# A change to a kernel

A Trainium2 kernel in raw Bass. Each change is traced through the code before it is run; then its result is given, and at the end why.

## The inputs

From the reference program:

~~~python
kernel_name = 'mk_seq_postln_d2_jaxref_r8_347a53'
~~~

The reference program's inputs, by name, type and shape:

~~~text
L0_attn_x: float32 [16, 256, 128]
L0_attn_ln1_g: float32 [128]
L0_attn_ln1_b: float32 [128]
L0_attn_w_qkv: float32 [128, 384]
L0_attn_b_qkv: float32 [384]
L0_attn_w_out: float32 [128, 128]
L0_attn_b_out: float32 [128]
L0_attn_ln2_g: float32 [128]
L0_attn_ln2_b: float32 [128]
L0_attn_w1: float32 [128, 512]
L0_attn_b1: float32 [512]
L0_attn_w2: float32 [512, 128]
L0_attn_b2: float32 [128]
L0_ffn_gate_weight: float32 [8, 128]
L0_ffn_w1: float32 [8, 512, 128]
L0_ffn_b1: float32 [8, 512]
L0_ffn_w2: float32 [8, 128, 512]
L0_ffn_b2: float32 [8, 128]
L1_attn_Wq: float32 [128, 128]
L1_attn_Wk: float32 [128, 128]
L1_attn_Wv: float32 [128, 128]
L1_attn_Wo: float32 [128, 128]
L1_attn_bo: float32 [128]
L1_ffn_gate_w: float32 [128, 8]
L1_ffn_w1: float32 [8, 128, 512]
L1_ffn_b1: float32 [8, 512]
L1_ffn_w2: float32 [8, 512, 128]
L1_ffn_b2: float32 [8, 128]
~~~

## The kernel

This version passes the check below. Parts that the changes do not touch are left out, as marked.

~~~python
import concourse.bass as bass
from concourse import mybir
from contextlib import ExitStack
P = 128
NB, TB, C = 16, 256, 128
T = NB * TB
NT = T // P
H, HD = 16, 8
BK = 64
E, F = 8, 512
FB = F // P
CT = 512
NC_ = T // CT
EPS = 1e-5
NEG = -1e30
KEEP_FROM = 4 * 128 * 6
ALU = mybir.AluOpType
ACT = mybir.ActivationFunctionType
AX = mybir.AxisListType
F32 = mybir.dt.float32
F32R = mybir.dt.float32r
F16 = mybir.dt.float16
# ... lines 23 to 25 left out
class Tally:
    def __init__(self, eng, sem, per, b):
        self.eng, self.sem, self.per, self.b, self.n = eng, sem, per, b, 0
    def inc(self, ins):
        ins.then_inc(self.sem, 1)
        self.n += 1
    def wait(self):
        self.eng.wait_ge(self.sem, self.b * self.per + self.n)
    def link(self, ins):
        self.inc(ins)
        self.wait()
class Turn:
    def __init__(self, i, off):
        self.n, self.p, self.half = i * 2 + off, off % 2, i + off // 2
        self.first = isinstance(i, int) and i * 2 + off < 1
        self.early = isinstance(i, int) and i * 2 + off < 2
def wait(eng, sem, value):
    if isinstance(value, int) and value <= 0:
        return
    eng.wait_ge(sem, value)
def settle(eng, passed):
    eng.sem_inc(passed, 1)
class Mem:
    def __init__(self, nc, ctx, tag):
        self.nc, self.ctx, self.tag, self.sems = nc, ctx, tag, []
        ctx.callback(self.clear)
    def clear(self):
        if self.sems:
            self.nc.clear_and_free_semaphores(self.sems)
            self.nc.all_engine_barrier()
    def sb(self, name, shape, dt=F32):
        return self.ctx.enter_context(self.nc.sbuf_tensor(f"{self.tag}__{name}", shape, dt))
    def ps(self, name, shape, dt=F32):
        return self.ctx.enter_context(self.nc.psum_tensor(f"{self.tag}__{name}", shape, dt))
    def sem(self, name):
        self.sems.append(self.nc.alloc_semaphore(f"{self.tag}__{name}"))
        return self.sems[-1]
PACKS = {
# ... lines 64 to 71 left out
def numbers(shape):
    n = 1
    for v in shape:
        n *= v
    return n
# ... lines 77 to 89 left out
class Split:
    def __init__(self, m, keep, w1, w2):
        n = w1.shape[1]
        size = min(n, 2048)
        self.stage = m.sb("stage", [P, 2, size])
        self.landed = [m.sem("landed0"), m.sem("landed1")]
        self.high_done, self.low_done = m.sem("split_high"), m.sem("split_low")
        self.parts = []
        for src, high, low in ((w1, keep["w1h"], keep["w1l"]), (w2, keep["w2h"], keep["w2l"])):
            for c in range(n // size):
                s = slice(c * size, (c + 1) * size)
                self.parts.append((src[:, s], high[:, s], low[:, s]))
    def load(self, sp):
        for c, (src, _, _) in enumerate(self.parts):
            wait(sp, self.low_done, c - 1)
            sp.dma_start(self.stage[:, c % 2], src).then_inc(self.landed[c % 2], 16)
    def high(self, act):
        for c, (_, high, _) in enumerate(self.parts):
            act.wait_ge(self.landed[c % 2], 16 * (c // 2 + 1))
            act.activation(high, self.stage[:, c % 2], ACT.Copy).then_inc(self.high_done, 1)
    def low(self, eng):
        for c, (_, high, low) in enumerate(self.parts):
            eng.wait_ge(self.high_done, c + 1)
            eng.tensor_tensor(low, self.stage[:, c % 2], high.bitcast(F32),
                              ALU.subtract).then_inc(self.low_done, 1)
def skewed(eng, n, step):
    step(Turn(0, 0), None, None)
    step(Turn(0, 1), Turn(0, 0), None)
    with eng.Fori(0, n // 2 - 1) as i:
        for off in (1, 2):
            step(Turn(i, off + 1), Turn(i, off), Turn(i, off - 1))
    last = n // 2 - 1
    step(None, Turn(last, 1), Turn(last, 0))
    step(None, None, Turn(last, 1))
# ... lines 124 to 129 left out
def attention_0(nc, d, keep, w1, w2):
    with ExitStack() as ctx:
        m = Mem(nc, ctx, "a")
        (a32, f32), (a16, f16), (abf, bf16) = (unpacked(m, n) for n in ("a32", "a16", "abf"))
        wq, wk, wv, wo = f32["wq"], f32["wk"], f32["wv"], f32["wo"]
        cols = f32["cols"]
        spread = f16["spread"]
        ident, ident16, identb, causal = keep["ident"], f16["ident16"], bf16["identb"], bf16["causal"]
# ... lines 138 to 141 left out
        half = m.sb("half", [P, 2])
        rstd = m.sb("rstd", [P, 2])
        hn = m.sb("hn", [P, 2, C])
        hT = m.sb("hT", [P, BK + TB])
        bv = m.sb("bv", [P, 4, P])
        high = m.sb("high", [P, 2, TB], F16)
        low = m.sb("low", [P, 2, TB], F16)
        qs = [m.sb(f"qs{p}", [P, 4, TB], F16) for p in range(2)]
        ks = [m.sb(f"ks{p}", [P, 4, BK + TB], F16) for p in range(2)]
        va = [m.sb(f"va{p}", [P, 4, H, 32]) for p in range(2)]
        mx = m.sb("mx", [P, 2, 4, 4])
        mpad = m.sb("mpad", [P, 2, 4, 4, 32], F16)
        q2 = m.sb("q2", [P, 2, 4, P], F16)
        pt = m.sb("pt", [P, 4, 512])
        ots = m.sb("ots", [P, 2, 512])
        rc = m.sb("rc", [P, 2, H])
        ob = [m.sb(f"ob{p}", [P, 2, C]) for p in range(2)]
        aT = m.sb("aT", [P, TB])
        S = m.ps("S", [P, 2, 512])
        ST = m.ps("ST", [P, 2, 512])
        OT = m.ps("OT", [P, 512])
        MI = m.ps("MI", [P, 512])
        W1 = m.ps("W1", [P, 512])
        W3 = m.ps("W3", [P, 512])
        MT = MI[:, 0:256].bitcast(F16).rearrange("p (a b) -> p a b", a=4)
        loaded = m.sem("loaded")
        cleared = m.sem("cleared")
        x_first, x_rest = m.sem("x_first"), m.sem("x_rest")
        xb_done = m.sem("xb_done")
        ln = m.sem("ln")
        var_done = m.sem("var_done")
        rstd_done = m.sem("rstd_done")
        pool_ln = m.sem("pool_ln")
        passed_pool, passed_dve = m.sem("passed_pool"), m.sem("passed_dve")
# ... lines 176 to 182 left out
        mpad_done = m.sem("mpad_done")
        mi_full = m.sem("mi_full")
        mi_free = m.sem("mi_free")
        st_full = m.sem("st_full")
        exp_done = m.sem("exp_done")
        causal_done = m.sem("causal_done")
        pv_done = m.sem("pv_done")
        ot_free = m.sem("ot_free")
        norm_own = m.sem("norm_own")
        w3_full = m.sem("w3_full")
        w3_free = m.sem("w3_free")
        x1_own = m.sem("x1_own")
        x1_done = m.sem("x1_done")
        LOADS = 9
        split = Split(m, keep, w1, w2)
        def rows_landed(eng, turn):
            eng.wait_ge(x_first if isinstance(turn.n, int) and turn.n < 2 else x_rest, 16)
        def rows(turn, a):
            return x[:, ds(turn.n * 2 + a, 1), :].rearrange("p a c -> p (a c)")
        g1, s1 = cols[:, 0:1], cols[:, 1:2]
# ... lines 203 to 205 left out
        def _(sp):
            sp.dma_start(x[:, 0:4, :], d["x"][:, 0:4, :]).then_inc(x_first, 16)
            for dst, src in ((a32[:], d["a32"]), (ident[:], d["ident"]), (a16[:], d["a16"]), (abf[:], d["abf"]),
                             (bo[:], d["b_out"].to_broadcast([P, C])), (bv[:], d["b_v"]),
                             (ks[0][:, :, 0:BK], d["kpad"]), (ks[1][:, :, 0:BK], d["kpad"]),
                             (keep["gate0"][:], d["gate0"])):
                sp.dma_start(dst, src).then_inc(loaded, 16)
            sp.dma_start(x[:, 4:NT, :], d["x"][:, 4:NT, :]).then_inc(x_rest, 16)
            split.load(sp)
        @block.gpsimd
        def _(pool):
# ... lines 217 to 222 left out
            for v in va:
                pool.memset(v[:, :, :, HD:HD + 1], 1.0).then_inc(cleared, 1)
            pool.wait_ge(cleared, 3)
            pool.wait_ge(loaded, 16 * LOADS)
            def step(pre, main, post):
                for what, k in ORDER_0:
                    if what == "stats" and pre:
# ... lines 230 to 250 left out
        def _(act):
            act.wait_ge(loaded, 16 * LOADS)
            act.wait_ge(cleared, 3)
            def step(pre, main, post):
                for what, k in ORDER_0:
                    if what == "hT" and pre:
                        act.wait_ge(w1_full, pre.n * 7 + 1)
                        act.activation(hT[:, BK:BK + TB], W1[:, 0:TB], ACT.Identity, scale=g1, bias=s1).then_inc(w1_free, 1)
                    if what == "qk" and pre:
                        act.wait_ge(w1_full, pre.n * 7 + 2)
# ... lines 261 to 272 left out
                            ins = act.activation(ks[pre.p][:, 2 * k - 4:2 * k - 2, BK:BK + TB], rows2,
                                                 ACT.Identity, bias=cols[:, 5:6])
                        ins.then_inc(w1_free, 1)
                    if what == "weights" and main:
                        act.wait_ge(st_full, main.n * 8 + k + 1)
                        if not (main.first and k < 4):
                            act.wait_ge(pv_done, main.n * 8 + k - 3)
                        act.activation(pt[:, k % 4, :], ST[:, k % 2, :], ACT.Exp,
                                       scale=scale).then_inc(exp_done, 1)
                    if what == "back" and main:
                        act.wait_ge(pv_done, main.n * 8 + 4 * k + 4)
                        if not main.first:
                            act.wait_ge(mi_full, main.n * 4 - 1 + k)
                        act.activation(ots[:, k, :], OT[:], ACT.Copy).then_inc(ot_free, 1)
                    if what == "turn" and post:
                        act.wait_ge(w3_full, post.n * 2 + 1)
                        act.activation(aT[:], W3[:, 0:TB], ACT.Copy).then_inc(w3_free, 1)
            skewed(act, NB, step)
            split.high(act)
        @block.vector
        def _(dve):
            dve.wait_ge(loaded, 16 * LOADS)
            dve.wait_ge(cleared, 3)
            def step(pre, main, post):
                for what, k in ORDER_0:
                    if what == "stats" and pre:
                        rows_landed(dve, pre)
                        wait(dve, rstd_done, 0 if pre.first else pre.n)
                        t = Tally(dve, ln, 3, pre.n)
                        for a in range(2):
                            t.inc(dve.bn_stats(st[:, a, :], rows(pre, a)))
                        t.wait()
                        settle(dve, passed_dve)
                        t.inc(dve.bn_aggr(mv[:, 0, :], st[:, 0, :]))
                        dve.bn_aggr(mv[:, 1, :], st[:, 1, :]).then_inc(var_done, 1)
                    if what == "norm" and pre:
                        wait(dve, w1_full, 0 if pre.first else pre.n * 7 - 6)
                        dve.wait_ge(rstd_done, pre.n + 1)
                        dve.tensor_scalar(hn[:, 0, :], rows(pre, 0), mv[:, 0, 0:1], rstd[:, 0:1],
# ... lines 312 to 321 left out
                    if what == "windows" and pre:
                        dve.wait_ge(w1_full, pre.n * 7 + 7)
                        wait(dve, pv_done, 0 if pre.early else (pre.n - 1) * 8)
                        dve.tensor_tensor(va[pre.p][:, :, :, 0:HD],
                                          W1[:].rearrange("p (w h e) -> p w h e", w=4, h=H),
                                          bv[:].rearrange("p w (h e) -> p w h e", h=H), ALU.add).then_inc(w1_free, 1)
                    if what == "scores" and main:
                        for g in range(4):
                            u = 4 * k + g
                            dve.wait_ge(s_full, main.n * 8 + u + 1)
                            dve.tensor_reduce(mx[:, k, :, g], S[:, u % 2, :].rearrange("p (a j) -> p a j", a=4),
                                              AX.X, ALU.max).then_inc(s_free, 1)
                        dve.wait_ge(s_free, main.n * 8 + 4 * k + 4)
                        wait(dve, mi_full, 0 if main.first else main.n * 4 - 3 + k)
                        t = Tally(dve, mx_own, 2, main.n)
                        t.n = k
                        t.link(dve.tensor_copy(mpad[:, k, :, :, 24], mx[:, k]))
                        dve.tensor_tensor(mpad[:, k, :, :, 25], mx[:, k], mpad[:, k, :, :, 24],
                                          ALU.subtract).then_inc(mpad_done, 1)
                    if what == "shift" and main:
                        dve.wait_ge(mi_full, main.n * 4 + k + 1)
                        wait(dve, st_full, 0 if main.first else main.n * 8 - 4 + 4 * k)
                        dve.tensor_tensor(q2[:, k], qs[main.p][:, :, k * P:(k + 1) * P], MT,
                                          ALU.subtract).then_inc(mi_free, 1)
                    if what == "back" and main:
                        o4 = MI[:].rearrange("p (h e) -> p h e", e=32)
                        dve.wait_ge(mi_full, main.n * 4 + 3 + k)
                        t = Tally(dve, norm_own, 2, main.n)
                        t.n = k
                        t.link(dve.reciprocal(rc[:, k, :], o4[:, :, HD]))
                        ins = dve.tensor_tensor(ob[main.p][:, k, :].rearrange("p (h e) -> p h e", h=H),
                                                o4[:, :, 0:HD], rc[:, k, :, None].to_broadcast([P, H, HD]),
                                                ALU.mult)
                        ins.then_inc(mi_free, 1)
                    if what == "output" and post:
                        dve.wait_ge(w3_full, post.n * 2 + 2)
                        dve.wait_ge(xb_done, post.n + 1)
                        t = Tally(dve, x1_own, 1, post.n)
                        x1 = keep["x1"][:, ds(post.n * 2, 2), :]
                        xs = keep["xs"][:, ds(post.n * 2, 2), :]
                        t.inc(dve.tensor_tensor(x1, W3[:, 0:TB].rearrange("p (t c) -> p t c", t=2),
                                                xs, ALU.add))
                        t.wait()
                        ins = dve.tensor_tensor(xs, x1, x[:, ds(post.n * 2, 2), :], ALU.add)
                        ins.then_inc(x1_done, 1)
            skewed(dve, NB, step)
        @block.tensor
        def _(pe):
            pe.wait_ge(loaded, 16 * LOADS)
            pe.wait_ge(cleared, 3)
            def step(pre, main, post):
                def job1(k):
                    if not (pre.first and k == 0):
                        pe.wait_ge(w1_free, pre.n * 7 + k)
                for what, k in ORDER_0:
# ... lines 377 to 382 left out
                    if what == "qk" and pre:
                        job1(1)
                        pe.matmul(W1[:, 0:TB], wq[:], hT[:, BK:BK + TB], start=True, stop=True)
                        pe.matmul(W1[:, TB:2 * TB], wk[:], hT[:, BK:BK + TB], start=True,
                                  stop=True).then_inc(w1_full, 1)
                    if what == "proj" and pre:
                        job1(2 + k)
# ... lines 390 to 400 left out
                    if what == "scores" and main:
                        pe.wait_ge(w1_free, main.n * 7 + 6)
                        for g in range(4):
                            u = 4 * k + g
                            if not (main.first and u < 2):
                                pe.wait_ge(s_free, main.n * 8 + u - 1)
                            r = slice(32 * g, 32 * g + 32)
                            for v in range(2):
                                w = 2 * k + v
                                for a in range(4):
                                    ins = pe.matmul(S[BK * v:BK * v + BK, u % 2, a * P:(a + 1) * P],
                                                    qs[main.p][r, a, w * BK:(w + 1) * BK],
                                                    ks[main.p][r, a, w * BK:w * BK + P],
                                                    start=(a == 0), stop=False, skip_group_check=True)
                            ins = pe.matmul(S[:, u % 2, :], identb[:], causal[:], start=False, stop=True,
                                            skip_group_check=True)
                            ins.then_inc(s_full, 1)
                    if what == "shift" and main:
                        pe.wait_ge(mpad_done, main.n * 2 + k + 1)
                        if not (main.first and k == 0):
                            pe.wait_ge(mi_free, main.n * 4 + k)
                        for a in range(4):
                            ins = pe.transpose(MT[:, a, :], mpad[:, k, a].rearrange("p g r -> p (g r)"),
                                               ident16[:])
                        ins.then_inc(mi_full, 1)
                    if what == "weights" and main:
                        t, g = k // 4, k % 4
                        pe.wait_ge(mi_free, main.n * 4 + t + 1)
                        if not (main.first and k < 2):
                            pe.wait_ge(exp_done, main.n * 8 + k - 1)
                        r = slice(32 * g, 32 * g + 32)
                        for v in range(2):
                            for a in range(4):
                                ins = pe.matmul(ST[:, k % 2, (4 * v + a) * BK:(4 * v + a + 1) * BK],
                                                ks[main.p][r, a, (2 * t + v) * BK:(2 * t + v) * BK + P],
                                                q2[r, t, a, v * BK:(v + 1) * BK], start=True, stop=True)
                        ins.then_inc(st_full, 1)
                    if what == "values" and main:
                        t, g = k // 4, k % 4
                        if g == 0 and not (main.first and t == 0):
                            pe.wait_ge(ot_free, main.n * 2 + t)
                        if k == 0:
                            pe.wait_ge(w1_free, main.n * 7 + 7)
                        pe.wait_ge(causal_done, main.n * 8 + k + 1)
                        for v in range(2):
                            for a in range(4):
                                ins = pe.matmul(OT[32 * g:32 * g + 32, a * P + v * BK:a * P + (v + 1) * BK],
                                                va[main.p][:, 2 * t + v, 4 * a + g, :],
                                                pt[:, k % 4, (4 * v + a) * BK:(4 * v + a + 1) * BK],
                                                start=True, stop=True)
                        ins.then_inc(pv_done, 1)
                    if what == "back" and main:
                        pe.wait_ge(ot_free, main.n * 2 + k + 1)
                        pe.wait_ge(mi_free, main.n * 4 + 2 + k)
                        for a in range(4):
                            ins = pe.transpose(MI[:, a * P:(a + 1) * P], ots[:, k, a * P:(a + 1) * P], ident[:])
                        ins.then_inc(mi_full, 1)
                    if what == "turn" and post:
                        if not post.first:
                            pe.wait_ge(w3_free, post.n)
                            pe.wait_ge(x1_done, post.n)
                        pe.wait_ge(mi_free, post.n * 4 + 4)
                        for a in range(2):
                            ins = pe.transpose(W3[:, a * P:(a + 1) * P], ob[post.p][:, a, :], ident[:])
                        ins.then_inc(w3_full, 1)
                    if what == "output" and post:
                        pe.wait_ge(w3_free, post.n + 1)
                        for a in range(2):
                            ins = pe.matmul(W3[:, a * P:(a + 1) * P], aT[:, a * P:(a + 1) * P], wo[:],
                                            start=True, stop=True)
                        ins.then_inc(w3_full, 1)
            skewed(pe, NB, step)
ORDER_M = [("post0", ()), ("stats", ()), ("norm", ()), ("hidden", (0, 1)), ("hidden", (2, 3)),
           ("post1", ()), ("down", (0, 1)), ("pre", ()), ("low1", ()), ("down", (2, 3)), ("post2", ()),
           ("low0", ())]
def experts(nc, tag, keep, d, n_exp, gelu, norm_first=False, transposed=False, gates=None, out=None):
    with ExitStack() as ctx:
        m = Mem(nc, ctx, tag)
        E_ = n_exp
        b1 = m.sb("b1", [P, E_ * FB])
# ... lines 481 to 500 left out
        else:
            tmp = m.sb("tmp", [P, CT])
            G = [m.sb(f"G{p}", [P, E_, CT]) for p in range(2)]
            g8 = [m.sb(f"g8{p}", [E_, CT]) for p in range(2)]
        HB = m.ps("HB", [P, 4, CT])
        YB = m.ps("YB", [P, 2, CT])
        PB = m.ps("PB", [P, CT])
        QB = m.ps("QB", [P, CT])
# ... lines 509 to 529 left out
        ago = min(2, E_)
        def par(turn, e):
            return e % ago
        all_f = tuple(range(FB))
        order = [(what, 0, f) for what, f in ORDER_M]
        if E_ > 1:
            order = [("pre", 0, all_f)]
            for e in range(E_):
                order += [("hidden", e + 1, all_f), ("down", e, all_f)]
                if e == 0:
                    order += [("post0", 0, all_f), ("norm", 0, all_f)]
        def chunk(t, turn):
            return t[:, ds(turn.n * CT, CT)]
        def parts_of(step):
            def go(pre, main, post):
                for what, k, fs in order:
                    ahead = what in ("stats", "pre", "low0") or (what == "hidden" and k == E_)
                    t = pre if ahead else main if what in ("hidden", "down") else post
                    if t:
                        step(what, t, k % E_, fs)
            return go
# ... lines 551 to 555 left out
            def step(what, t, k, fs):
                if what == "pre" and gates is not None:
                    if not t.early:
                        sp.wait_ge(acc_done, t.n - 1)
                    src = gates[:, ds(t.n * CT, CT)]
                    sp.dma_start(g8[t.p][:], src).then_inc(g_in[t.p], 16)
                    sp.dma_start(G[t.p][:], src[None, :, :].to_broadcast([P, E_, CT])).then_inc(g_in[t.p], 16)
                if what == "norm" and out is not None:
                    sp.wait_ge(xn_done, t.n + 1)
                    sp.dma_start(out[:, ds(t.n * 4, 4), :], xn[:]).then_inc(stored, 16)
# ... lines 566 to 599 left out
        def _(act):
            act.wait_ge(loaded, 16 * len(loads))
            def step(what, t, k, fs):
                if what == "pre" and norm_first:
# ... lines 604 to 608 left out
                    act.wait_ge(qb_free, t.n + 1)
                    act.activation(chunk(keep["xh"], t), h2[:], ACT.Copy).then_inc(xh_done, 1)
                if what == "hidden":
                    j, q = t.n * E_ + k, par(t, k)
                    new = isinstance(j, int) and j < ago
                    for f in fs:
# ... lines 615 to 619 left out
                        if f % 2:
# ... lines 621 to 623 left out
                            act.activation(hh[:, q, f - 1:f + 1], hf[:, q, f - 1:f + 1],
                                           ACT.Copy).then_inc(hi_done, 1)
                if what == "down" and norm_first and fs[-1] == FB - 1:
                    act.wait_ge(y_full, t.n + 1)
                    act.activation(acc[:, t.p], YB[:, 0], ACT.Identity, bias=cols[:, 2:3]).then_inc(y_free, 1)
                if what == "post1":
                    act.wait_ge(pb_full, t.n * jobs + 2)
                    if not t.first:
                        act.wait_ge(xTl_done, t.n)
                        act.wait_ge(pb_full, t.n * jobs)
                    act.activation(xT[:], PB[:], ACT.Copy).then_inc(pb_free, 1)
                    act.wait_ge(pb_free, t.n * jobs + 2)
                    act.activation(chunk(keep["xh"], t), xT[:], ACT.Copy).then_inc(xTh_done, 1)
            skewed(act, NC_, parts_of(step))
        @block.vector
        def _(dve):
            def step(what, t, k, fs):
                x1 = lambda a: keep["x1"][:, ds(t.n * 4 + a, 1), :].rearrange("p a c -> p (a c)")
                if what == "stats":
                    c = Tally(dve, ln0, 11, t.n)
                    for a in range(4):
                        c.inc(dve.bn_stats(st0[:, a, :], x1(a)))
                    c.wait()
                    settle(dve, passed_dve)
                    for a in range(4):
                        ins = dve.bn_aggr(mv0[:, a, :], st0[:, a, :])
                        ins.then_inc(var0_done, 1) if a == 3 else c.inc(ins)
                if what == "pre" and norm_first:
                    if not t.first:
# ... lines 653 to 687 left out
                if what == "post0":
# ... lines 689 to 699 left out
                    for a in range(4):
                        c.inc(dve.bn_stats(st[:, a, :], r[:, a, :]))
                    c.wait()
                    settle(dve, passed_dve)
                    for a in range(4):
                        ins = dve.bn_aggr(mv[:, a, :], st[:, a, :])
                        ins.then_inc(var_done, 1) if a == 3 else c.inc(ins)
                if what == "norm":
                    c = Tally(dve, ln1, 10, t.n)
# ... lines 709 to 712 left out
                    for a in range(4):
                        ins = dve.tensor_scalar(xn[:, a, :], r[:, a, :], mv[:, a, 0:1], rstd[:, a:a + 1],
                                                ALU.subtract, ALU.mult)
                        ins.then_inc(xn_done, 1) if a == 3 else c.inc(ins)
                if what == "post2":
                    dve.wait_ge(pb_full, t.n * jobs + 3)
# ... lines 719 to 722 left out
        def _(pe):
            def split_product(dst, wh, wl, xh, xl, first, last):
                pe.matmul(dst, wh, xh, start=first, stop=False)
                pe.matmul(dst, wh, xl, start=False, stop=False)
                return pe.matmul(dst, wl, xh, start=False, stop=last)
            def step(what, t, k, fs):
# ... lines 729 to 735 left out
                if what == "hidden":
# ... lines 737 to 740 left out
                    for f in fs:
# ... lines 742 to 744 left out
                        split_product(HB[:, f], keep["w1h"][:, s], keep["w1l"][:, s], chunk(keep["xh"], t),
                                      chunk(keep["xl"], t), True, True).then_inc(h_full, 1)
                if what == "down":
                    j, q = t.n * E_ + k, par(t, k)
# ... lines 749 to 758 left out
                    if k == 0 and not norm_first:
                        pe.wait_ge(loaded, 16 * len(loads))
                        pe.wait_ge(g_in[t.p], (t.half + 1) * 32)
                        if not t.first:
                            pe.wait_ge(qb_free, t.n)
                        pe.matmul(QB[:], b2[:], g8[t.p][:], start=True, stop=True).then_inc(qb_full, 1)
                if what == "post0":
                    if norm_first:
# ... lines 767 to 788 left out
def threshold(nc, keep, gates_dram, w1, w2):
    with ExitStack() as ctx:
        m = Mem(nc, ctx, "t")
        N = NT * E
        L = keep["logits"][:].rearrange("p a e -> p (a e)")
# ... lines 794 to 811 left out
        CP = m.ps("CP", [P, 512])
        TP = m.ps("TP", [P, 512])
        split = Split(m, keep, w1, w2)
        own = m.sem("own")
# ... lines 816 to 818 left out
        TURNS, EACH = 5, 3
        PAIRS = TURNS * EACH
# ... lines 821 to 835 left out
            def count(n):
                for k in range(n):
                    ins = dve.tensor_scalar(below[:, k], Ls[:], cand[:, k:k + 1].bitcast(F32), None, ALU.is_lt,
                                            ALU.add, accum_out=cnt[:, k:k + 1])
                ins.then_inc(counted, 1)
# ... lines 841 to 869 left out
        def _(pe):
            def sum_up(n):
                pe.matmul(CP[:, 0:n], ones[:], cnt[:, 0:n], start=True, stop=True).then_inc(summed, 1)
            pe.wait_ge(counted, 1)
            sum_up(1)
# ... lines 875 to 885 left out
        def _(sp):
            split.load(sp)
            sp.wait_ge(copied, 1)
            rows = gates_dram.rearrange("e (t j) -> (e t) j", j=P).rearrange("(a p) j -> p a j", p=P)
            sp.dma_start(rows, gT[:]).then_inc(sent, 16)
            sp.wait_ge(sent, 16)
        @block.scalar
        def _(act):
            split.high(act)
        @block.gpsimd
        def _(pool):
            split.low(pool)
# ... lines 898 to 902 left out
LH, GH = 4, 12
GW = GH * HD
def attention_1(nc, d, keep, gates, w1, w2):
    with ExitStack() as ctx:
        m = Mem(nc, ctx, "b")
        (b32, f32), (b16, f16), (bbf, bf16) = (unpacked(m, n) for n in ("b32", "b16", "bbf"))
        wql, wkl, wg, wo = f32["wql"], f32["wkl"], f32["wg"], f32["wo"]
        cols = f32["cols"]
        same_head, before, gate1 = f32["same_head"][0:GW], f32["before"], f32["gate1"]
        ident16, identb, causal, causalT = f16["ident16"], bf16["identb"], bf16["causal"], bf16["causalT"]
# ... lines 913 to 919 left out
        va = [m.sb(f"va{p}", [P, 2, LH, 32]) for p in range(2)]
# ... lines 921 to 934 left out
        pt = m.sb("pt", [P, 2, LH, 2 * P])
        ots = m.sb("ots", [P, 2, P])
# ... lines 937 to 940 left out
        ob = [m.sb(f"ob{p}", [P, 2, C]) for p in range(2)]
        aT = m.sb("aT", [P, TB])
# ... lines 943 to 964 left out
        SS = m.ps("SS", [P, 2, 512])
        OT = m.ps("OT", [P, 512])
        MI = m.ps("MI", [P, 512])
        W1 = m.ps("W1", [P, 512])
        WG = m.ps("WG", [P, 2, 512])
        W3 = m.ps("W3", [P, 512])
        MT = MI[:, 0:P // 2].bitcast(F16)
# ... lines 972 to 979 left out
        def ready(eng):
            eng.wait_ge(s["loaded"], 16 * len(loads))
            eng.wait_ge(s["cleared"], 3)
        ahead = ("fetch", "copy", "xT", "project", "wide", "features", "queries", "qT")
        behind = ("turn", "mix", "norm", "next", "router", "rank", "gates")
        def parts_of(act):
            def go(pre, main, post):
                for what, k in ORDER_1:
                    t = pre if what in ahead else post if what in behind else main
                    if t:
                        act(what, t, k)
            return go
        block = ctx.enter_context(nc.Block())
        @block.sync
        def _(sp):
            for dst, src in loads:
                sp.dma_start(dst, src).then_inc(s["loaded"], 16)
            def part(what, t, k):
                if what == "fetch":
                    if not t.early:
                        sp.wait_ge(s["split_low"], t.n - 1)
                    for a, (src, _, _) in enumerate(split_to):
                        sp.dma_start(stage[:, t.p, a], src[:, ds(t.n * share, share)]).then_inc(s["landed%d" % t.p], 16)
                if what == "gates":
                    sp.wait_ge(s["w3_free"], t.n * 5 + 5)
                    for a in range(2):
                        sp.dma_start(gates[:, ds(t.n * TB + a * P, P)],
                                     gT[a * E:(a + 1) * E, :]).then_inc(s["sent"], 16)
# ... lines 1008 to 1057 left out
        def _(act):
            ready(act)
            def part(what, t, k):
                if what == "xT":
                    act.wait_ge(s["w1_full"], t.n * 3 + 1)
                    if not t.first:
                        act.wait_ge(s["wg_full"], t.n)
                    act.activation(xT[:], W1[:, 0:TB], ACT.Copy).then_inc(s["w1_free"], 1)
                if what == "project":
                    act.wait_ge(s["w1_full"], t.n * 3 + 2)
# ... lines 1068 to 1072 left out
                if what == "features":
# ... lines 1074 to 1079 left out
                    if not t.early:
                        act.wait_ge(s["mi_full"], (t.n - 1) * 6)
                    act.activation(gv[t.p][:, :, 0:GW], v[:, :, LH * HD:], ACT.Copy)
                    act.activation(va[t.p][:, :, :, 0:HD],
                                   v[:, :, 0:LH * HD].rearrange("p a (h e) -> p a h e", e=HD),
                                   ACT.Copy).then_inc(s["keys_done"], 1)
                    act.activation(qe[:], qd[:], ACT.Exp).then_inc(s["qe_done"], 1)
                if what == "qT":
                    act.wait_ge(s["w1_full"], t.n * 3 + 3)
                    if not t.early:
                        act.wait_ge(s["mi_full"], (t.n - 2) * 6 + 4)
                    act.activation(qT[t.p][:], W1[0:GW, 0:TB], ACT.Copy).then_inc(s["w1_free"], 1)
                if what == "weights":
                    act.wait_ge(s["ss_full"], t.n * 4 + 3 + k)
                    if not t.first:
                        act.wait_ge(s["pv_done"], t.n * 2 - 1 + k)
                    n = P * (k + 1)
                    act.activation(pt[:, k, :, 0:n],
                                   SS[:].rearrange("p b (h j) -> p (b h) j", h=2)[:, :, 0:n],
                                   ACT.Exp, scale=scale).then_inc(s["ss_free"], 1)
                if what == "linear":
                    act.wait_ge(s["mi_full"], t.n * 6 + 4)
                    act.activation(ob[t.p][BK:P, 0, LH * HD:], MI[BK:P, 0:GW], ACT.Copy)
                    act.activation(ob[t.p][:, 1, LH * HD:], MI[:, GW:2 * GW], ACT.Copy).then_inc(s["mi_free"], 1)
# ... lines 1104 to 1232 left out
                    dve.tensor_copy(lg[:], W3[:, 0:2 * E].rearrange("p (a e) -> p a e", a=2)).then_inc(s["w3_free"], 1)
# ... lines 1234 to 1264 left out
            def job(full, free, per, t, k):
                if not (t.first and k == 0):
                    pe.wait_ge(s[free], t.n * per + k)
                return lambda ins: ins.then_inc(s[full], 1)
            def heads_in_turn(product, mask, n, count):
                for hb in range(2):
                    if hb:
                        ins.then_inc(s["first_heads"], 1)
                        pe.wait_ge(s["first_heads"], count)
                    for b in range(2):
                        product(2 * b + hb, SS[:, b, hb * 2 * P:hb * 2 * P + n], hb == 0)
                    for b in range(2):
                        ins = pe.matmul(SS[:, b, hb * 2 * P:hb * 2 * P + n], identb[:], mask, start=False,
                                        stop=(hb == 1), skip_group_check=True)
                return ins
# ... lines 1280 to 1306 left out
                    def product(g, dst, first):
                        rows = slice(32 * g, 32 * g + 32)
                        pe.matmul(dst, qs[t.p][rows, k * P:(k + 1) * P], ks[t.p][rows, 0:n], start=first,
                                  stop=False, skip_group_check=True)
# ... lines 1311 to 1318 left out
                    def product(g, dst, first):
                        rows = slice(32 * g, 32 * g + 32)
                        for w in range(k + 1):
                            pe.matmul(dst[:, w * P:(w + 1) * P], ks[t.p][rows, w * P:(w + 1) * P], q2[rows, k],
                                      start=first and w == 0, stop=False, skip_group_check=True)
# ... lines 1324 to 1386 left out
def program(nc, d, out):
    gates0 = nc.dram_tensor("gates0", [E, T], F32, kind="Internal").ap()
    gates1 = nc.dram_tensor("gates1", [E, T], F32, kind="Internal").ap()
    with ExitStack() as ctx:
        m = Mem(nc, ctx, "keep")
        keep = {"ident": m.sb("ident", [P, P]), "gate0": m.sb("gate0", [P, E]),
                "xh": m.sb("xh", [P, T], F32R), "xl": m.sb("xl", [P, T], F32R),
                "xa": m.sb("xa", [P, NT, C]), "logits": m.sb("logits", [P, NT, E])}
        with ExitStack() as c2:
            m2 = Mem(nc, c2, "early")
            keep["x1"], keep["xs"] = m2.sb("x1", [P, NT, C]), m2.sb("xs", [P, NT, C])
# ... lines 1398 to 1412 left out
def heads_to_rows(w, rows, copies=(0, 1, 2)):
    import numpy as np
    lead = w.shape[:-1]
    out = np.zeros(lead + (rows, 4, 32), w.dtype)
    v = w.reshape(lead + (rows, 4, HD))
    for r in copies:
        out[..., HD * r:HD * r + HD] = v
    return out.reshape(lead + (rows, P))
# ... lines 1421 to 1449 left out
def pack(name, arrays):
    import numpy as np
    return np.concatenate([arrays[part].reshape(P, -1) for part, _ in PACKS[name][1]], 1)
# ... lines 1453 to 1465 left out
    own = {"wq": w[:, :C], "wk": w[:, C:2 * C], "wv": w[:, 2 * C:], "wo": a["L0_attn_w_out"], "cols": cols,
           "spread": c["spread"], "ident16": c["ident16"], "identb": c["identb"], "causal": c["causal64"]}
# ... lines 1468 to 1494 left out
    own = {"wql": heads_to_rows(wq[:, :n], 1)[:, 0], "wkl": heads_to_rows(wk[:, :n], 1)[:, 0],
           "wg": np.concatenate([wq[:, n:], wk[:, n:], wv], 1), "wo": a["L1_attn_Wo"], "cols": bc,
           "same_head": np.pad(c["same_head"], ((0, P - GW), (0, 0))), "before": c["before"],
           "gate1": a["L1_ffn_gate_w"], "ident16": c["ident16"], "identb": c["identb"],
           "causal": c["causal128"], "causalT": c["causal128T"]}
# ... lines 1500 to 1503 left out
def kernel(**inputs):
# ... lines 1505 to 1509 left out
    for name, a in layout({k: np.asarray(v) for k, v in inputs.items()}).items():
        a = np.ascontiguousarray(a)
        arrays[name] = a
        d[name] = nc.dram_tensor(name, a.shape, mybir.dt.from_np(a.dtype), kind="ExternalInput").ap()
    tokens = "s (t p) c -> p (s t) c"
    d["x"] = d["x"].rearrange(tokens, p=P)
    out = nc.dram_tensor("out", (NB, TB, C), F32, kind="ExternalOutput").ap()
# ... lines 1517 to 1519 left out
~~~

## The check

Each version is built for the chip and then run in the instruction-level simulator with its race detector on. The run must end, and the outputs must be finite and agree with the reference within bounds. A version can fail by a data race, a semaphore race, a deadlock, NaN or inf, wrong values, a read of memory that it has not written, or a refusal by the build. The simulator fills memory that was never written with NaN and refuses most reads of bytes that still belong to an earlier tile.

## Change 1, to the kernel above

~~~diff
--- before.py
+++ after.py
@@ -148,21 +148,21 @@
         low = m.sb("low", [P, 2, TB], F16)
         qs = [m.sb(f"qs{p}", [P, 4, TB], F16) for p in range(2)]
         ks = [m.sb(f"ks{p}", [P, 4, BK + TB], F16) for p in range(2)]
-        va = [m.sb(f"va{p}", [P, 4, H, 32]) for p in range(2)]
+        va = [m.sb(f"va{p}", [P, 4, H, HD + 1]) for p in range(2)]
         mx = m.sb("mx", [P, 2, 4, 4])
         mpad = m.sb("mpad", [P, 2, 4, 4, 32], F16)
         q2 = m.sb("q2", [P, 2, 4, P], F16)
         pt = m.sb("pt", [P, 4, 512])
-        ots = m.sb("ots", [P, 2, 512])
         rc = m.sb("rc", [P, 2, H])
         ob = [m.sb(f"ob{p}", [P, 2, C]) for p in range(2)]
         aT = m.sb("aT", [P, TB])
         S = m.ps("S", [P, 2, 512])
         ST = m.ps("ST", [P, 2, 512])
-        OT = m.ps("OT", [P, 512])
+        O = m.ps("O", [P, 512])
         MI = m.ps("MI", [P, 512])
         W1 = m.ps("W1", [P, 512])
         W3 = m.ps("W3", [P, 512])
+        O2 = O[:, 0:2 * H * (HD + 1)].rearrange("p (t h e) -> p t h e", t=2, h=H)
         MT = MI[:, 0:256].bitcast(F16).rearrange("p (a b) -> p a b", a=4)
         loaded = m.sem("loaded")
         cleared = m.sem("cleared")
@@ -279,11 +279,6 @@
                             act.wait_ge(pv_done, main.n * 8 + k - 3)
                         act.activation(pt[:, k % 4, :], ST[:, k % 2, :], ACT.Exp,
                                        scale=scale).then_inc(exp_done, 1)
-                    if what == "back" and main:
-                        act.wait_ge(pv_done, main.n * 8 + 4 * k + 4)
-                        if not main.first:
-                            act.wait_ge(mi_full, main.n * 4 - 1 + k)
-                        act.activation(ots[:, k, :], OT[:], ACT.Copy).then_inc(ot_free, 1)
                     if what == "turn" and post:
                         act.wait_ge(w3_full, post.n * 2 + 1)
                         act.activation(aT[:], W3[:, 0:TB], ACT.Copy).then_inc(w3_free, 1)
@@ -332,27 +327,27 @@
                             dve.tensor_reduce(mx[:, k, :, g], S[:, u % 2, :].rearrange("p (a j) -> p a j", a=4),
                                               AX.X, ALU.max).then_inc(s_free, 1)
                         dve.wait_ge(s_free, main.n * 8 + 4 * k + 4)
-                        wait(dve, mi_full, 0 if main.first else main.n * 4 - 3 + k)
+                        wait(dve, mi_full, 0 if main.first else main.n * 2 - 1 + k)
                         t = Tally(dve, mx_own, 2, main.n)
                         t.n = k
                         t.link(dve.tensor_copy(mpad[:, k, :, :, 24], mx[:, k]))
                         dve.tensor_tensor(mpad[:, k, :, :, 25], mx[:, k], mpad[:, k, :, :, 24],
                                           ALU.subtract).then_inc(mpad_done, 1)
                     if what == "shift" and main:
-                        dve.wait_ge(mi_full, main.n * 4 + k + 1)
+                        dve.wait_ge(mi_full, main.n * 2 + k + 1)
                         wait(dve, st_full, 0 if main.first else main.n * 8 - 4 + 4 * k)
                         dve.tensor_tensor(q2[:, k], qs[main.p][:, :, k * P:(k + 1) * P], MT,
                                           ALU.subtract).then_inc(mi_free, 1)
                     if what == "back" and main:
-                        o4 = MI[:].rearrange("p (h e) -> p h e", e=32)
-                        dve.wait_ge(mi_full, main.n * 4 + 3 + k)
+                        o4 = O2[:, k]
+                        dve.wait_ge(pv_done, main.n * 8 + 4 * k + 4)
                         t = Tally(dve, norm_own, 2, main.n)
                         t.n = k
                         t.link(dve.reciprocal(rc[:, k, :], o4[:, :, HD]))
                         ins = dve.tensor_tensor(ob[main.p][:, k, :].rearrange("p (h e) -> p h e", h=H),
                                                 o4[:, :, 0:HD], rc[:, k, :, None].to_broadcast([P, H, HD]),
                                                 ALU.mult)
-                        ins.then_inc(mi_free, 1)
+                        ins.then_inc(ot_free, 1)
                     if what == "output" and post:
                         dve.wait_ge(w3_full, post.n * 2 + 2)
                         dve.wait_ge(xb_done, post.n + 1)
@@ -412,20 +407,21 @@
                                                     qs[main.p][r, a, w * BK:(w + 1) * BK],
                                                     ks[main.p][r, a, w * BK:w * BK + P],
                                                     start=(a == 0), stop=False, skip_group_check=True)
-                            ins = pe.matmul(S[:, u % 2, :], identb[:], causal[:], start=False, stop=True,
+                            own = S[:, u % 2, :].rearrange("p (a j) -> p a j", a=4)[:, :, BK:P]
+                            ins = pe.matmul(own, identb[:], causal[:, :, BK:P], start=False, stop=True,
                                             skip_group_check=True)
                             ins.then_inc(s_full, 1)
                     if what == "shift" and main:
                         pe.wait_ge(mpad_done, main.n * 2 + k + 1)
                         if not (main.first and k == 0):
-                            pe.wait_ge(mi_free, main.n * 4 + k)
+                            pe.wait_ge(mi_free, main.n * 2 + k)
                         for a in range(4):
                             ins = pe.transpose(MT[:, a, :], mpad[:, k, a].rearrange("p g r -> p (g r)"),
                                                ident16[:])
                         ins.then_inc(mi_full, 1)
                     if what == "weights" and main:
                         t, g = k // 4, k % 4
-                        pe.wait_ge(mi_free, main.n * 4 + t + 1)
+                        pe.wait_ge(mi_free, main.n * 2 + t + 1)
                         if not (main.first and k < 2):
                             pe.wait_ge(exp_done, main.n * 8 + k - 1)
                         r = slice(32 * g, 32 * g + 32)
@@ -437,29 +433,23 @@
                         ins.then_inc(st_full, 1)
                     if what == "values" and main:
                         t, g = k // 4, k % 4
-                        if g == 0 and not (main.first and t == 0):
-                            pe.wait_ge(ot_free, main.n * 2 + t)
+                        if g == 0 and not main.first:
+                            pe.wait_ge(ot_free, main.n * 2 + t - 1)
                         if k == 0:
                             pe.wait_ge(w1_free, main.n * 7 + 7)
                         pe.wait_ge(causal_done, main.n * 8 + k + 1)
-                        for v in range(2):
-                            for a in range(4):
-                                ins = pe.matmul(OT[32 * g:32 * g + 32, a * P + v * BK:a * P + (v + 1) * BK],
+                        for a in range(4):
+                            for v in range(2):
+                                ins = pe.matmul(O2[BK * v:BK * v + BK, t, 4 * a + g, :],
+                                                pt[:, k % 4, (4 * v + a) * BK:(4 * v + a + 1) * BK],
                                                 va[main.p][:, 2 * t + v, 4 * a + g, :],
-                                                pt[:, k % 4, (4 * v + a) * BK:(4 * v + a + 1) * BK],
                                                 start=True, stop=True)
                         ins.then_inc(pv_done, 1)
-                    if what == "back" and main:
-                        pe.wait_ge(ot_free, main.n * 2 + k + 1)
-                        pe.wait_ge(mi_free, main.n * 4 + 2 + k)
-                        for a in range(4):
-                            ins = pe.transpose(MI[:, a * P:(a + 1) * P], ots[:, k, a * P:(a + 1) * P], ident[:])
-                        ins.then_inc(mi_full, 1)
                     if what == "turn" and post:
                         if not post.first:
                             pe.wait_ge(w3_free, post.n)
                             pe.wait_ge(x1_done, post.n)
-                        pe.wait_ge(mi_free, post.n * 4 + 4)
+                        pe.wait_ge(ot_free, post.n * 2 + 2)
                         for a in range(2):
                             ins = pe.transpose(W3[:, a * P:(a + 1) * P], ob[post.p][:, a, :], ident[:])
                         ins.then_inc(w3_full, 1)
~~~

### Trace

1. Hunks in order.
- Buffers: `va` free width per head goes 32 to `HD + 1` = 9; `ots` is dropped; PSUM `OT` becomes `O` with a view `O2`.
- ACT: the "back" copy is dropped.
- DVE scores and shift: `mi_full` counts go from 4 to 2 per turn.
- DVE back: reads `O2[:, k]`, waits on `pv_done`, increments `ot_free`.
- PE scores: the mask matmul covers only columns `BK:P` of each 128.
- PE shift and weights: `mi_free` goes to 2 per turn.
- PE values: output `O2[BK*v.., t, 4a+g, :]`, operands swapped, `ot_free` wait lowered by one.
- PE back: removed. PE turn: waits on `ot_free`.

2. Shapes of the new product. `pt[:, k % 4, ...]` is [128, 64], the stationary operand; `va[..., 4a+g, :]` is [128, 9], the moving one. The output is 64 partitions by 9 columns at partition 0 or 64. Both inputs are fp32 in SBUF. `O2` covers 2*8*9 = 144 of 512 fp32 columns, one bank. Banks: S 2, ST 2, O, MI, W1, W3 total 8, as before. These are legal.

3. Accumulation bits in O. Every values matmul has `start=True, stop=True`, so each one overwrites its own columns. Clearing the quadrant's bits destroys no data, as the Trainium skill's PSUM page says bits are cleared and not data. No partial sum is lost.

4. Who writes `va`? Columns 0:8 come from DVE "windows", column 8 from `pool.memset(v[:, :, :, HD:HD + 1], 1.0)`. Those are all 9 columns that the matmul reads. Part of the pool's clearing is left out and is not needed for this coverage.

5. Does the mask still work? `own` is [128, 4, 64] and `causal[:, :, BK:P]` must match it. The shape of `causal` is set in left-out lines; `numbers(shape)` suggests that packed parts may have several dimensions, and nothing printed settles it. The first 64 columns of a window are the preceding block, whose mask would be zero under a causal look-back. Those columns get no stop matmul, but `skip_group_check=True` is given and the Trainium skill says `last_mm` has no observable effect. The values in the left-out table are open.

6. `mi_full` counts. PE shift is now the only incrementer, two per turn. DVE shift at turn 0 waits for 1 and 2; at turn 5 for 11 and 12; at turn 15 for 31 and 32, the total. DVE scores waits for 2n-1+k: at n=5, k=0 that is 9, the first shift of turn 4, which read `mpad[:, 0]`. Correct.

7. `mi_free` counts. DVE shift alone increments, two per turn. PE shift at n=5 waits for 10 then 11, so the preceding MT read is done. PE weights waits for 2n+t+1: 11 and 12, so `q2[:, t]` is written. Correct; MI has no other printed user left.

8. `ot_free` counts. DVE back adds two per turn. PE turn waits for 2n+2, so both halves of `ob` are written. PE values at n=5: t=0 waits for 9 (back 0 of turn 4), t=1 waits for 10 (back 1 of turn 4). Bytes of `O2[:, t]` are therefore free before they are rewritten. In turn 0 no wait is needed by bytes. No deadlock appears: back waits only on `pv_done` 8n+4 and 8n+8, which no same-turn back gates.

9. Are bytes the right granularity, though? `O2[:, 0]` and `O2[:, 1]` are columns 0:72 and 72:144 of one bank, on the same 128 partitions. The Trainium skill's PSUM page says TensorE writing and VectorE reading one bank in one quadrant collide even at disjoint columns, and that a guard must go by bank and quadrant. So the question is whether PE writes half 1 while DVE reads half 0.

10. Trace turn 0. PE issues values 0..3 and the fourth brings `pv_done` to 4. DVE back 0 waits `pv_done >= 4`, then runs `reciprocal(rc[:, 0, :], o4[:, :, HD])` and the multiply, both reading bank O. PE values 4 has `g == 0 and not main.first` false, so there is no `ot_free` wait; it needs `causal_done >= 5`. Then it writes `O2[..., 1, ...]` in that same bank.

11. Can another chain put back 0 before values 4? `causal_done` 5 follows from exponent 4, whose ACT waits are `st_full >= 5` and, since k=4, `pv_done >= 1`. Weights 4 waits for `mi_free` 2, given by DVE shift 1. In the original MI count shift 1 was job 2 and back 0 job 3 (`main.n * 4 + 3 + k`), so shift 1 precedes back 0 on DVE, and that chain says nothing about back 0. The old code had `ot_free >= 1` here, and its ACT copy preceded that.

12. A middle turn, n=5: values 4 waits for `ot_free >= 10`, which is back 1 of turn 4; back 0 of turn 5 would be count 11. Same gap. PE also waits on `w1_free` and `s_free` for other jobs; whether one of those is placed between in `ORDER_0` is left out, so an accidental chain cannot be excluded, but no printed line forms one.

13. Across turns: values 0 of turn n waits for only back 0 of n-1, while back 1 of n-1 reads the bank. Here DVE shift 0 of turn n comes after that back on the in-order DVE queue, and weights 0 waits on its `mi_free`, so this pair is ordered.

14. Remaining reuse. `ob[p]` of turn n-2: DVE "output" for n-2 waited on `w3_full >= 2(n-2)+2` in the preceding step, after PE turn read it. `pt[:, k % 4]` is held by `pv_done >= 8n+k-3`. `va[p]` is held by `pv_done >= (n-1)*8`. The dropped ACT copy takes its own waits away, and no other printed ACT line needs them.

15. Weighing. Counts, shapes and byte reuse hold. The fault that remains is bank O: VectorE's back 0 read and TensorE's values 4..7 writes share bank and quadrants with no printed ordering, in each turn. The mask's shape and the placement in `ORDER_0` are the uncertain points. The forecast is a PSUM bank conflict.

Verdict before the run: it fails with a data race (chance of passing: 32 in 100).

### Result

The version failed with a data race.

~~~text
PsumBankConflict: PSUM bank conflict (core 0): PE WRITE(a__O) and the earlier DVE READ(a__O) both use PSUM bank 4, partitions 0-31, and nothing orders them: the earlier instruction is DVE instruction #33 and engine PE is only synchronized with DVE instructions through #31.
Prior Instruction I-634 : DVE TensorTensor wait:S[a__norm_own]>=1 out=[dt.float32@a__ob0_set:[[256, 128], [1, 128]]] in=[dt.float32@a__O_set:[[512, 128], [9, 16], [1, 8]], dt.float32@a__rc_set:[[32, 128], [1, 16], [0, 8]]] op=AluOpType.mult  update:S[a__ot_free]++1
Current Instruction I-1231 :  PE Matmult wait:S[a__causal_done]>=5 out=[dt.float32@a__O_set+144:[[512, 64], [1, 9]]] in=[dt.float32@a__va0_set+288:[[576, 128], [1, 9]], dt.float32@a__pt_set:[[2048, 128], [1, 64]]] start_tensor_calc=True stop_tensor_calc=True tile_size=(128, 64) tile_position=(0, 0) 
~~~

## Trying a fix

Step 10 found this. `a__O_set+144` is column 72 of fp32, the start of `O2[:, 1]`, written after `causal_done` 5; DVE #33 is back 0's multiply, which brings `ot_free` to 1. The lowered, turn-0-skipping `ot_free` wait must again cover the preceding half's back, by bank.

~~~diff
--- before.py
+++ after.py
@@ -434,6 +434,6 @@
                     if what == "values" and main:
                         t, g = k // 4, k % 4
-                        if g == 0 and not main.first:
-                            pe.wait_ge(ot_free, main.n * 2 + t - 1)
+                        if g == 0 and not (main.first and t == 0):
+                            pe.wait_ge(ot_free, main.n * 2 + t)
                         if k == 0:
                             pe.wait_ge(w1_free, main.n * 7 + 7)
~~~

Values 4 of turn n now waits for `ot_free` 2n+1, back 0 of that turn; values 0 waits for 2n, back 1 of the turn before. Back 0 needs only `pv_done` 8n+4, already issued. A deadlock would need earlier DVE work that depends on values 4, but PE was already synchronized through #31, likely the instruction just before the reciprocal. Hidden mask values or a later fault remain the smaller risk. Chance of passing: 87 in 100.

The patched version passed the check.

The patched version passed in the simulator; it was not run on a chip. The patch cures the fault and gives up values 4 to 7 beside back 0. Raising the count at t=0 is likely redundant by step 13, and no run tested it alone.

"`a__O_set+144` is column 72 of fp32": it is column 144, 16*9. "Back 0 needs only `pv_done`": its multiply also waits on `norm_own`.

## Why change 1 failed

The rule comes from the message and the Trainium skill's PSUM page: two engines in one bank and quadrant collide even at disjoint columns, so freeing one half of `O` does not free the bank for a TensorE write.

Before the change, the wait `ot_free >= main.n * 2 + t` held each half's first values matmul until ACT had copied the half before out of the single bank. A chip would be harmed if the accesses overlap in time: status 1004 and wrong reads (not run).

The trace in hindsight. The forecast was right. Steps 9 to 11 decided it.

False: step 2, "144 of 512 fp32 columns": 2*16*9 = 288. Step 9, "columns 0:72 and 72:144": 0:144 and 144:288. Step 8, "back waits only on `pv_done`": `t.link` also waits on `norm_own`. Step 13, "waits for only back 0 of n-1", holds for the `ot_free` wait alone: values 0 also waits on `w1_free` and `causal_done`, and the step itself uses the latter's chain.

The mask doubt of step 5 is settled for the check's inputs: the patched version keeps the narrowed mask matmul and its values agreed with the reference. Step 12's doubt about a chain through `ORDER_0` is settled for turn 0 by the message; for a middle turn no run without the wait got that far. Step 11's link from exponent 4 to `causal_done` rests on left-out lines.

To carry over. When a change packs two halves of a PSUM buffer into one bank and relaxes a wait to a per-half count, check that every read or write of one half by one engine is ordered against the reads and writes of the other half by any other engine, by bank and quadrant and not by columns.
